# A change to a kernel

A Trainium2 kernel in Tile. Each change is traced through the code before it is run; then its result is given, and at the end why.

## The kernel

This version passes the check below. Parts that the changes do not touch are left out, as marked.

~~~python
from contextlib import ExitStack
from itertools import cycle
import concourse.bass as bass
import concourse.tile as tile
from concourse import mybir
from concourse.masks import make_identity, make_upper_triangular
from concourse._compat import with_exitstack
F32 = mybir.dt.float32
U32 = mybir.dt.uint32
I32 = mybir.dt.int32
AF = mybir.ActivationFunctionType
ALU = mybir.AluOpType
AX = mybir.AxisListType
SP, PE = mybir.EngineType.SP, mybir.EngineType.PE
DVE, POOL = mybir.EngineType.DVE, mybir.EngineType.Pool
ACT = mybir.EngineType.Activation
P = 128
EPS = 1e-5
L2_EPS = 1e-12
TB = 256
TOPK = 2
@with_exitstack
def kernel_body(ctx: ExitStack, tc: tile.TileContext, a: dict, out: bass.AP):
# ... lines 24 to 26 left out
    T, C = x.shape
    H = a["Wg"].shape[1]
    D = C // H
    KC = C // P
    KCONV = a["conv_w"].shape[2]
    HALO = KCONV - 1
    FF = a["Wgate"].shape[1]
    NF = FF // P
    E, _, I = a["w_gate"].shape
    SI = a["sw_gate"].shape[1]
    GU = 2 * I
    WE = KC * GU + 2 * C
    NS = SI // P
    TAIL = SI - NS * P
    NT = TB // P
    NB = T // TB
    NH = NT * H
    NP = NT * TOPK
    assert T % TB == 0 and NT == 2 and KC == 2 and P < I <= 2 * P and TAIL == 64 and E == 8
    ES = T + P
    NR = T * TOPK // P + E - 1
    ROWS = E * ES + E * P
    const = ctx.enter_context(tc.tile_pool(name="const", bufs=1))
    wpool = ctx.enter_context(tc.tile_pool(name="weights", bufs=1))
    act = ctx.enter_context(tc.tile_pool(name="act", bufs=1))
    attention = ExitStack()
    att = attention.enter_context(
        tc.tile_pool(name="attention", bufs=1, side="right", reuse_waits="tile")
    )
    small = ctx.enter_context(tc.tile_pool(name="small", bufs=2))
    ps = ctx.enter_context(tc.tile_pool(name="ps", bufs=2, space=bass.MemoryType.PSUM))
    BANKS = {"A": 2, "B": 1, "M": 3, "S": 1, "D": 1}
    def psum(part):
        return ps.tile([P, 512], F32, tag=part, name=f"ps{part}", bufs=BANKS[part])
    ident = const.tile([P, P], F32, name="ident")
    make_identity(nc, ident)
    ones = const.tile([P, P], F32, name="ones")
    nc.gpsimd.memset(ones, 1.0)
    neg_half = const.tile([P, NT], F32, name="neg_half")
    nc.gpsimd.memset(neg_half, -0.5)
    earlier = const.tile([P, P], F32, name="earlier")
    make_upper_triangular(nc, earlier, diag=False)
    W = C + 2
    zeros = const.tile([P, W], F32, name="zeros")
    nc.gpsimd.memset(zeros, 0.0)
    nc.gpsimd.memset(zeros[:, C : C + 1], float(T * TOPK))
    first_pair_i = const.tile([P, NB * NT], I32, name="first_pair_i")
    nc.gpsimd.iota(first_pair_i, [[P * TOPK, NB * NT]], base=0, channel_multiplier=TOPK)
    first_pair = const.tile([P, NB * NT], F32, name="first_pair")
    count_i = const.tile([P, NR], I32, name="count_i")
    nc.gpsimd.iota(count_i, [[1, NR]], base=0, channel_multiplier=0)
    count = const.tile([P, NR], F32, name="count")
    experts_iota = count[:, 0:E]
    first_rows = const.tile([P, E], F32, name="first_rows")
    block_rows = const.tile([P, NR], F32, name="block_rows")
    xs = tc.dram_tile([ROWS, W], F32, name="xs")
    ys = tc.dram_tile([T * TOPK, C], F32, name="ys")
    def in_tokens(ap, b):
        return ap[b * TB : (b + 1) * TB, :].rearrange("(n p) c -> p n c", p=P)
    x_tiles = {}
    def load_x(b):
        x_tiles[b] = act.tile([P, NT, C], F32, tag="x", name=f"x_{b}", bufs=NB)
        nc.sync.dma_start(x_tiles[b], in_tokens(x, b))
    def in_rows(ap):
        return ap.rearrange("(k p) n -> p k n", p=P)
    first, gate_names = ("ln1w", "ln1b", "conv_b"), ("big", "bog")
    out_names = ("ln2w", "ln2b", "gnw", "gnb")
    setup = [act.tile([P, NT, C], F32, tag="h1", name=f"setup{i}", bufs=3) for i in range(3)]
    in_rows_, gate_rows = setup[0][0 : len(first), 0, :], setup[0][0 : len(gate_names), 1, :]
    bg_row, out_rows = setup[1][0:1, 0, :], setup[1][0 : len(out_names), 1, :]
    r_rows = setup[2][0 : E + 1, 0, :]
    load_x(0)
    for r, nm in enumerate(first):
        nc.scalar.dma_start(in_rows_[r : r + 1, :], a[nm].unsqueeze(0))
    conv_w = const.tile([P, KC, KCONV], F32, name="conv_w")
    nc.scalar.dma_start(conv_w, a["conv_w"].rearrange("(k p) o j -> p k (o j)", p=P))
    warm = const.tile([P, NT], F32, name="warm")
    nc.scalar.activation(warm, neg_half, AF.Silu)
    w_qk = att.tile([P, KC, 2 * C], F32, name="w_qk")
    nc.sync.dma_start(w_qk[:, :, C:], in_rows(a["Wk"]))
    w_v = att.tile([P, KC, C], F32, name="w_v")
    nc.sync.dma_start(w_v, in_rows(a["Wv"]))
    w_io = att.tile([P, KC, 2 * C], F32, name="w_io")
    nc.sync.dma_start(w_io[:, :, 0:C], in_rows(a["Wig"]))
    head_rows = {nm: const.tile([P, D], F32, name=nm) for nm in ("vnw", "vnb", "mnw", "mnb")}
    for r, nm in enumerate(gate_names):
        nc.scalar.dma_start(gate_rows[r : r + 1, :], a[nm].unsqueeze(0))
    bg_raw = const.tile([1, H], F32, name="bg_raw")
    nc.scalar.dma_start(bg_raw, a["bg"].unsqueeze(0))
    for nm in ("vnw", "vnb"):
        nc.scalar.dma_start(head_rows[nm], a[nm].partition_broadcast(P))
    load_x(1)
    w_g_raw = const.tile([P, KC, H], F32, name="w_g_raw")
    nc.sync.dma_start(w_g_raw, in_rows(a["Wg"]))
    nc.sync.dma_start(w_qk[:, :, 0:C], in_rows(a["Wq"]))
    nc.sync.dma_start(w_io[:, :, C:], in_rows(a["Wog"]))
    def load_out_rows():
        for r, nm in enumerate(out_names):
            nc.gpsimd.dma_start(out_rows[r : r + 1, :], a[nm].unsqueeze(0))
    def load_rows():
        for nm in ("mnw", "mnb"):
            nc.gpsimd.dma_start(head_rows[nm], a[nm].partition_broadcast(P))
        nc.gpsimd.dma_start(r_rows[0:E, :], a["router_w"])
        nc.gpsimd.dma_start(r_rows[E : E + 1, :], a["shared_gate_w"].unsqueeze(0))
    w_o = att.tile([P, KC, C], F32, name="w_o")
    nc.sync.dma_start(w_o, in_rows(a["Wo"]))
    load_x(2)
    w_gate = wpool.tile([P, KC, FF], F32, name="w_gate")
    nc.sync.dma_start(w_gate, in_rows(a["Wgate"]))
    w_val = wpool.tile([P, KC, FF], F32, name="w_val")
    nc.sync.dma_start(w_val, in_rows(a["Wval"]))
    w_out = wpool.tile([P, NF, C], F32, name="w_out")
    nc.sync.dma_start(w_out, in_rows(a["Wout"]))
    for b in range(3, NB):
        load_x(b)
    s_gu = wpool.tile([P, KC, (2 * NS + 1) * P], F32, name="s_gu")
# ... lines 143 to 147 left out
    ):
        nc.sync.dma_start(s_gu[:, :, c0:c1], in_rows(src))
    s_down = wpool.tile([P, NS + 1, C], F32, name="s_down")
    nc.sync.dma_start(s_down[:, 0:NS, :], in_rows(a["sw_down"][0 : NS * P, :]))
    nc.sync.dma_start(s_down[0:TAIL, NS, :], a["sw_down"][NS * P :, :])
    cols_a = const.tile([P, KC, len(first)], F32, name="cols_a")
    cols_b = const.tile([P, KC, len(gate_names) + 1], F32, name="cols_b")
    cols_c = const.tile([P, KC, len(out_names)], F32, name="cols_c")
    w_r = const.tile([P, KC, E + 1], F32, name="w_r")
    def to_columns(*groups):
        for src, dst in groups:
            n = src.shape[0]
            pt = psum("S")
            for k in range(KC):
                nc.tensor.transpose(
                    pt[:, k * 16 : k * 16 + n], src[:, k * P : (k + 1) * P], ident[:n, :n]
                )
            nc.vector.tensor_copy(
                dst, pt[:, 0 : KC * 16].rearrange("p (k n) -> p k n", k=KC)[:, :, 0:n]
            )
    (ln1w, ln1b, conv_b), (big_h, bog_h, bg_h), (ln2w, ln2b, gnw, gnb) = (
        [[cols[:, k, r : r + 1] for k in range(KC)] for r in range(cols.shape[2])]
        for cols in (cols_a, cols_b, cols_c)
    )
    w_g = att.tile([P, KC, C], F32, name="w_g")
    wv_sum = const.tile([P, KC * H], F32, name="wv_sum")
    wv_heads = w_v.rearrange("p k (h d) -> p (k h) d", d=D)
    def center_weights():
        nc.vector.tensor_reduce(wv_sum, wv_heads, AX.X, ALU.add)
        nc.vector.scalar_tensor_tensor(
            wv_heads, wv_sum.unsqueeze(2).to_broadcast([P, KC * H, D]), -1.0 / D, wv_heads,
            ALU.mult, ALU.add,
        )
    def spread_decay():
        nc.vector.tensor_copy(
            w_g.rearrange("p k (h r) -> p k h r", r=D),
            w_g_raw.unsqueeze(3).to_broadcast([P, KC, H, D]),
        )
    def vector_columns():
        to_columns((in_rows_, cols_a))
    def gate_columns():
        nc.vector.tensor_copy(
            bg_row.rearrange("o (h r) -> o h r", r=D), bg_raw.unsqueeze(2).to_broadcast([1, H, D])
        )
        to_columns((gate_rows, cols_b[:, :, 0:2]), (bg_row, cols_b[:, :, 2:]))
        nc.vector.tensor_scalar(cols_b, cols_b, 0.5, None, ALU.mult)
    def way_out_columns():
        to_columns((out_rows, cols_c))
        nc.vector.tensor_scalar(cols_c[:, :, 3:], cols_c[:, :, 3:], 0.5, None, ALU.mult)
        nc.vector.tensor_scalar(cols_c[:, :, 2:3], cols_c[:, :, 2:3], 2.0, None, ALU.mult)
    def tables_ready():
        to_columns((r_rows, w_r))
        nc.vector.tensor_copy(count, count_i)
        nc.vector.tensor_scalar(first_rows, experts_iota, float(ES), None, ALU.mult)
        nc.vector.tensor_scalar(block_rows, count, float(P), None, ALU.mult)
        nc.gpsimd.tensor_copy(first_pair, first_pair_i)
        nc.gpsimd.memset(seen, 0.0)
        nc.gpsimd.memset(s_down[TAIL:, NS, :], 0.0)
        nc.gpsimd.memset(shid[TAIL:, NS, :], 0.0)
    def rsqrt(part, y, t):
        w = small.tile(list(t.shape), F32, tag=f"rw{part}{t.shape[1]}", name="rw")
        nc.vector.tensor_scalar(
            y.bitcast(I32), t.bitcast(I32), -0.5, float(0x5F1FFFF9), ALU.mult, ALU.add
        )
        for by, less in ((-0.703952253, 1.68191391), (-0.50000016, 1.50000048)):
            nc.vector.tensor_tensor(w, y, y, ALU.mult)
            nc.vector.scalar_tensor_tensor(w, w, by, t, ALU.mult, ALU.mult)
            nc.vector.scalar_tensor_tensor(y, w, less, y, ALU.add, ALU.mult)
    def stats(part, src):
        nt = src.shape[1]
        st = small.tile([P, nt, 6], F32, tag=f"st{part}", name="ln_st")
        mv = small.tile([P, nt, 2], F32, tag=f"mv{part}", name="ln_mv", bufs=4)
        for n in range(nt):
            nc.vector.bn_stats(st[:, n, :], src[:, n, :])
            nc.vector.bn_aggr(mv[:, n, :], st[:, n, :])
        return mv
    def behind(*engines):
        traced, held = nc.cur_bb.bb.instructions, ExitStack()
        for engine in engines:
            last = next((i for i in reversed(traced) if i.engine == engine), None)
            if last is not None:
                held.enter_context(tc.issue_after(last))
        return held
    def scale_of(part, src):
        mv = stats(part, src)
        nt = src.shape[1]
        rs = small.tile([P, nt], F32, tag=f"rs{part}", name="ln_rs")
        nc.gpsimd.tensor_scalar(rs, mv[:, :, 1], EPS, None, ALU.add)
        nc.gpsimd.tensor_tensor(rs, rs, neg_half[:, 0:nt], ALU.pow)
        return mv, rs
    def normalize(part, dst, src, mv, rs):
        nt = src.shape[1]
        nb = small.tile([P, nt], F32, tag=f"nb{part}", name="ln_nb")
        nc.vector.scalar_tensor_tensor(nb, mv[:, :, 0], -1.0, rs, ALU.mult, ALU.mult)
        for n in range(nt):
            nc.scalar.activation(
                dst[:, n, :], src[:, n, :], AF.Identity, bias=nb[:, n : n + 1],
                scale=rs[:, n : n + 1],
            )
    def heads(t):
        return t.rearrange("p n (h d) -> p (n h) d", d=D)
    def per_head(s):
        return s.unsqueeze(2).to_broadcast([P, NH, D])
    def over_heads(row):
        return row.unsqueeze(1).to_broadcast([P, NH, D])
    def center(dst, src):
        total = small.tile([P, NH], F32, tag="hn_sum", name="hn_sum")
        nc.vector.tensor_reduce(total, heads(src), AX.X, ALU.add)
        nc.vector.scalar_tensor_tensor(
            heads(dst), per_head(total), -1.0 / D, heads(src), ALU.mult, ALU.add
        )
    def squares(part, t):
        sq = att.tile([P, NT, C], F32, tag=f"sq{part}", name="sq", bufs=2)
        nc.scalar.activation(sq, t, AF.Square)
        return sq
    def head_sums(dst, t):
        nc.vector.tensor_reduce(dst, heads(t), AX.X, ALU.add)
    def to_channels(part, src):
        pt = psum(part)
        for k in range(KC):
            for n in range(NT):
                nc.tensor.transpose(
                    pt[:, k * TB + n * P : k * TB + (n + 1) * P], src[:, n, k * P : (k + 1) * P],
                    ident,
                )
        return pt.rearrange("p (k t) -> p k t", k=KC)
    def product(po, lhs, rhs):
        for i in range(len(lhs)):
            nc.tensor.matmul(po, lhs[i], rhs[i], start=(i == 0), stop=(i == len(lhs) - 1))
    def tok(n):
        return slice(n * P, (n + 1) * P)
    live = [{} for _ in range(NB)]
    seen = const.tile([P, 2, E], F32, name="seen")
    shid = act.tile([P, NS + 1, TB], F32, name="shid")
    halo, last = [None], [None]
    def enter(b):
        t, xt = live[b], x_tiles[b]
        def enter_stats():
            mv = stats("L", xt)
            inner = small.tile([P, NT], F32, tag="inner", name=f"inner_{b}", bufs=3)
            va = small.tile([P, NT], F32, tag="va", name=f"va_{b}", bufs=3)
            nc.gpsimd.tensor_scalar(va, mv[:, :, 1], 1.0 + EPS, EPS * EPS, ALU.mult, ALU.add)
            nc.gpsimd.tensor_tensor(inner, va, neg_half, ALU.pow)
            t.update(mv=mv, inner=inner, va=va)
        def enter_back():
            mv, inner, va = t["mv"], t["inner"], t["va"]
            outer = small.tile([P, NT], F32, tag="outer", name=f"outer_{b}")
            nc.gpsimd.tensor_scalar(outer, mv[:, :, 1], EPS, None, ALU.add)
            nc.gpsimd.tensor_tensor(outer, outer, neg_half, ALU.pow)
            back = small.tile([P, NT], F32, tag="back", name=f"back_{b}", bufs=5)
            nc.gpsimd.tensor_tensor(back, va, inner, ALU.mult)
            nc.gpsimd.tensor_tensor(back, back, outer, ALU.mult)
            t.update(back=back)
        def enter_norm():
            ln = att.tile([P, NT, C], F32, tag="ln1", name=f"ln1_{b}", bufs=5)
            normalize("L", ln, xt, t["mv"], t["inner"])
            t.update(ln=ln)
        return enter_stats, enter_back, enter_norm
    def project(b):
        t = live[b]
        banks = cycle("AMAM" if b < 3 else "A")
        ss = {}
        def hT():
            hT_ = att.tile([P, KC, HALO + TB], F32, tag="hT", name=f"hT_{b}", bufs=3)
            if halo[0] is None:
                nc.gpsimd.memset(hT_[:, :, 0:HALO], 0.0)
            else:
                nc.gpsimd.tensor_copy(hT_[:, :, 0:HALO], halo[0][:, :, TB : TB + HALO])
            pt = to_channels(next(banks), t["ln"])
            for k in range(KC):
                nc.scalar.activation(
                    hT_[:, k, HALO:], pt[:, k, :], AF.Identity, bias=ln1b[k], scale=ln1w[k]
                )
            halo[0] = t["hT"] = hT_
        def tap0():
            t["xc"] = att.tile([P, KC, TB], F32, tag="xc", name=f"xc_{b}", bufs=2)
            for k in range(KC):
                nc.scalar.activation(
                    t["xc"][:, k, :], t["hT"][:, k, 0:TB], AF.Identity, bias=conv_b[k],
                    scale=conv_w[:, k, 0:1],
                )
        def tap(k, j):
            def run():
                xc = t["xc"][:, k, :]
                nc.vector.scalar_tensor_tensor(
                    xc, t["hT"][:, k, j : j + TB], conv_w[:, k, j : j + 1], xc, ALU.mult, ALU.add
                )
            run.__name__ = f"tap{j}{k}"
            return run
        def silu():
            nc.scalar.activation(t["xc"], t["xc"], AF.Silu)
        def values(name, w, bufs):
            def run():
                dst = att.tile([P, NT, C], F32, tag=name, name=f"{name}_{b}", bufs=bufs)
                po = psum(next(banks))
                for n in range(NT):
                    c0 = HALO + n * P
                    product(
                        po[:, n * C : (n + 1) * C], [t["hT"][:, k, c0 : c0 + P] for k in range(KC)],
                        [w[:, k, :] for k in range(KC)],
                    )
                nc.scalar.copy(dst, po.rearrange("p (n c) -> p n c", n=NT))
                t[name], t["sq" + name] = dst, squares("A", dst)
            run.__name__ = name
            return run
        def ksum():
            ss["kv"] = small.tile([P, 2, NH], F32, tag="ss", name=f"ss_{b}")
            head_sums(ss["kv"][:, 0, :], t["sqk"])
            nc.vector.tensor_scalar(
                ss["kv"][:, 0, :], ss["kv"][:, 0, :], 4.0, 4.0 * L2_EPS, ALU.mult, ALU.add
            )
        def vsum():
            head_sums(ss["kv"][:, 1, :], t["sqv"])
            nc.vector.tensor_scalar(
                ss["kv"][:, 1, :], ss["kv"][:, 1, :], 1.0 / D, EPS, ALU.mult, ALU.add
            )
            t["rkv"] = small.tile([P, 2 * NH], F32, tag="rkv", name=f"rkv_{b}")
            rsqrt("A", t["rkv"], ss["kv"].rearrange("p j n -> p (j n)"))
        def qsum():
            sq = small.tile([P, NH], F32, tag="ssq", name=f"ssq_{b}")
            head_sums(sq, t["sqq"])
            t["eq"] = small.tile([P, NH], F32, tag="eq", name=f"eq_{b}", bufs=3)
            nc.gpsimd.tensor_scalar(t["eq"], sq, D * EPS, D * EPS * L2_EPS, ALU.mult, ALU.add)
        def vscale():
            v, k_ = t["v"], t["k"]
            nc.vector.tensor_tensor(heads(v), heads(v), per_head(t["rkv"][:, NH:]), ALU.mult)
            nc.vector.tensor_tensor(heads(v), heads(v), over_heads(head_rows["vnw"]), ALU.mult)
            nc.vector.tensor_tensor(heads(v), heads(v), over_heads(head_rows["vnb"]), ALU.add)
            nc.vector.tensor_tensor(heads(k_), heads(k_), per_head(t["rkv"][:, 0:NH]), ALU.mult)
        def vk():
            nc.vector.tensor_tensor(t["v"], t["v"], t["k"], ALU.mult)
        def gate(name, w, off, bias, bufs):
            def run():
                g = att.tile([P, KC, TB], F32, tag=name, name=f"{name}_{b}", bufs=bufs)
                po = psum(next(banks))
                for m in range(KC):
                    c0 = off + m * P
                    product(
                        po[:, m * TB : (m + 1) * TB], [w[:, k, c0 : c0 + P] for k in range(KC)],
                        [t["xc"][:, k, :] for k in range(KC)],
                    )
                for m in range(KC):
                    nc.scalar.activation(
                        g[:, m, :], po[:, m * TB : (m + 1) * TB], AF.Tanh, bias=bias[m], scale=0.5
                    )
                if name == "decay":
                    nc.gpsimd.tensor_scalar(g, g, 0.5, 0.5, ALU.mult, ALU.add)
                t[name] = g
            run.__name__ = name
            return run
        return (
            hT, tap0, *(tap(k, j) for k in range(KC) for j in range(1, KCONV)), silu,
            values("k", w_qk[:, :, C:], 2), ksum, values("v", w_v, 2), vsum,
            values("q", w_qk[:, :, 0:C], 3), qsum, vscale, vk,
            gate("gate_in", w_io, 0, big_h, 2), gate("decay", w_g, 0, bg_h, 2),
            gate("gate_out", w_io, C, bog_h, 4),
        )
    def remember(b):
        t = live[b]
        bank = "S" if b < NB - 1 else "A"
        sm = small.tile([P, NH], F32, tag="sm", name=f"sm_{b}", bufs=2)
        rm = small.tile([P, NH], F32, tag="rm", name=f"rm_{b}", bufs=2)
        def scan():
            u = t["gate_in"]
            nc.vector.scalar_tensor_tensor(
                u, u, 1.0, to_channels(bank, t["v"]), ALU.add, ALU.mult
            )
            mem = att.tile([P, KC, TB], F32, tag="mem", name=f"mem_{b}", bufs=2)
            for k in range(KC):
                nc.vector.tensor_tensor_scan(
                    mem[:, k, :], t["decay"][:, k, :], u[:, k, :],
                    0.0 if last[0] is None else last[0][:, k, TB - 1 : TB], ALU.mult, ALU.add,
                )
            last[0] = t["mem"] = mem
        def memT():
            pt = psum(bank)
            for n in range(NT):
                for k in range(KC):
                    nc.tensor.transpose(
                        pt[:, n * C + k * P : n * C + (k + 1) * P], t["mem"][:, k, tok(n)], ident
                    )
            t["o"] = att.tile([P, NT, C], F32, tag="o", name=f"o_{b}", bufs=2)
            center(t["o"], pt.rearrange("p (n c) -> p n c", n=NT))
            t["sqo"] = squares("B", t["o"])
        def msum():
            head_sums(sm, t["sqo"])
            nc.vector.tensor_scalar(sm, sm, 1.0 / D, EPS, ALU.mult, ALU.add)
            rsqrt("B", rm, sm)
        def oscale():
            o = t["o"]
            nc.vector.tensor_tensor(heads(o), heads(o), per_head(rm), ALU.mult)
            nc.vector.tensor_tensor(heads(o), heads(o), over_heads(head_rows["mnw"]), ALU.mult)
            nc.vector.tensor_tensor(heads(o), heads(o), over_heads(head_rows["mnb"]), ALU.add)
        def oq():
            nc.vector.tensor_tensor(t["o"], t["o"], t["q"], ALU.mult)
            center(t["o"], t["o"])
            t["sqo"] = squares("B", t["o"])
        def osum():
            head_sums(sm, t["sqo"])
            nc.vector.tensor_tensor(sm, sm, t["eq"], ALU.add)
            rsqrt("B", rm, sm)
        def onorm():
            nc.vector.tensor_tensor(heads(t["o"]), heads(t["o"]), per_head(rm), ALU.mult)
        return scan, memT, msum, oscale, oq, osum, onorm
    def leave(b):
        t = live[b]
        def oT():
            pt = to_channels("B", t["o"])
            oT_ = att.tile([P, KC, TB], F32, tag="oT", name=f"oT_{b}", bufs=2)
            for k in range(KC):
                nc.scalar.activation(
                    oT_[:, k, :], pt[:, k, :], AF.Identity, bias=gnb[k], scale=gnw[k]
                )
            nc.vector.scalar_tensor_tensor(oT_, t["gate_out"], 1.0, oT_, ALU.add, ALU.mult)
            t["oT"] = oT_
        def h1():
            po = psum("B")
            h = act.tile([P, NT, C], F32, tag="h1", name=f"h1_{b}", bufs=3)
            for n in range(NT):
                product(
                    po[:, n * C : (n + 1) * C], [t["oT"][:, k, tok(n)] for k in range(KC)],
                    [w_o[:, k, :] for k in range(KC)],
                )
            for n in range(NT):
                nc.vector.scalar_tensor_tensor(
                    h[:, n, :], t["ln"][:, n, :], t["back"][:, n : n + 1],
                    po[:, n * C : (n + 1) * C], ALU.mult, ALU.add,
                )
            t["h1"] = h
        def ln2_stats():
            t["ln2"] = scale_of("B", t["h1"])
        def ln2_norm():
            ln = att.tile([P, NT, C], F32, tag="ln2", name=f"ln2_{b}", bufs=2)
            normalize("B", ln, t["h1"], *t["ln2"])
            t["ln2"] = ln
        def h2T():
            h2T_ = act.tile([P, KC, TB], F32, tag="h2T", name=f"h2T_{b}", bufs=2)
            pt = to_channels("B", t["ln2"])
            for k in range(KC):
                nc.scalar.activation(
                    h2T_[:, k, :], pt[:, k, :], AF.Identity, bias=ln2b[k], scale=ln2w[k]
                )
            t["h2T"] = h2T_
        return oT, h1, ln2_stats, ln2_norm, h2T
    def perceptron(b):
        t = live[b]
        y, h1 = x_tiles[b], t["h1"]
# ... lines 495 to 497 left out
        LAG = 2
        nothing = zeros[:, 0:C].bitcast(mybir.dt.bfloat16)
        nc.tensor.matmul(total, nothing[:, 0:P], nothing, start=True, stop=False)
        def down(f):
            for n in range(NT):
                nc.tensor.matmul(
                    total[:, n * C : (n + 1) * C], hids[f][:, tok(n)], w_out[:, f, :],
                    start=False, stop=(f == NF - 1 and n == NT - 1),
                )
        for f in range(NF):
# ... lines 508 to 510 left out
            hid = act.tile([P, TB], F32, tag="hid", name=f"hid_{b}_{f}", bufs=4)
# ... lines 512 to 525 left out
    KEEP_FROM, LATE_FROM, AHEAD = 4, 5, 3
    NG = 2 * NB
    scatters, returns = [], []
    def apart(inst, others):
        for other in others:
            tc.declare_no_dep(inst, other, reason="every pair and every padding has its own rows")
        others.append(inst)
    def after(inst, others):
        for other in others:
            tc.add_manual_dep(
                inst, other.name,
                mybir.DependencyInfo(mybir.DependencyClass.Sync, mybir.DependencyReason.DATA),
                reason="reads rows that it may have written",
            )
    def route(b):
        t = live[b]
        ln = act.tile([P, NT, W], F32, tag="ln3", name=f"ln3_{b}", bufs=2)
# ... lines 543 to 547 left out
        yT = act.tile([P, KC, TB], F32, tag="yT", name=f"yT_{b}", bufs=NB - KEEP_FROM + 1)
        nc.scalar.copy(yT, to_channels("M", ln))
        yield
        po = psum("M")
# ... lines 552 to 556 left out
        lg = small.tile([P, NT, E + 1], F32, tag="lg", name=f"lg_{b}")
# ... lines 558 to 561 left out
        top = small.tile([P, NT, E], F32, tag="top", name=f"top_{b}")
        idx = small.tile([P, NT, E], U32, tag="idx", name=f"idx_{b}")
# ... lines 564 to 566 left out
        idf = small.tile([P, NT, TOPK], F32, tag="idf", name=f"idf_{b}")
        nc.vector.tensor_copy(idf, idx[:, :, 0:TOPK])
        nc.gpsimd.tensor_copy(ln[:, :, C + 1], idf[:, :, 0])
        mask = small.tile([P, NP, E], F32, tag="mask", name=f"mask_{b}")
# ... lines 571 to 576 left out
        chosen = small.tile([P, NT, E], F32, tag="chosen", name=f"chosen_{b}")
# ... lines 578 to 584 left out
        rank = small.tile([P, NT, E], F32, tag="rank", name=f"rank_{b}")
# ... lines 586 to 589 left out
        at = small.tile([P, NT, TOPK, E], F32, tag="at", name=f"at_{b}")
# ... lines 591 to 595 left out
        rows_f = small.tile([P, NP], F32, tag="rows_f", name=f"rows_f_{b}")
        nc.vector.tensor_reduce(rows_f, at.rearrange("p n j e -> p (n j) e"), AX.X, ALU.add)
        rows = small.tile([P, NP], I32, tag="rows", name=f"rows_{b}")
# ... lines 599 to 607 left out
        th = small.tile([P, NT, 2], F32, tag="th", name=f"th_{b}")
# ... lines 609 to 611 left out
        wt = small.tile([P, NT, 3], F32, tag="wt", name=f"wt_{b}", bufs=NB)
# ... lines 613 to 617 left out
    all_banks = cycle("MAMDBMAS")
    def shared(b, banks=cycle("S")):
        t = live[b]
        rhs = [t["yT"][:, k, :] for k in range(KC)]
        def chunk(c):
            return [s_gu[:, k, c * P : (c + 1) * P] for k in range(KC)]
# ... lines 624 to 652 left out
    def new_part(b):
        part_of[b] = act.tile([P, NT, C], F32, tag="f", name=f"f_{b}", bufs=NB)
        return part_of[b]
# ... lines 656 to 658 left out
    def tables():
        pc = psum("M")
        nc.tensor.matmul(pc[:, 0:E], ones, seen[:, 0, :], start=True, stop=True)
        n_e = small.tile([P, E], F32, tag="n_e", name="n_e", bufs=1)
        nc.vector.tensor_copy(n_e, pc[:, 0:E])
        pad_i = small.tile([P, E], I32, tag="pad_i", name="pad_i", bufs=1)
# ... lines 665 to 667 left out
        full = moe.tile(shape, F32, tag="full", name="full")
# ... lines 669 to 672 left out
        blocks = small.tile([P, E], F32, tag="blocks", name="blocks", bufs=1)
        nc.vector.tensor_reduce(blocks, full, AX.X, ALU.add)
        ends = small.tile([P, E], F32, tag="ends", name="ends", bufs=1)
        nc.vector.tensor_tensor_scan(ends, ones[:, 0:E], blocks, 0.0, ALU.mult, ALU.add)
        shape = [P, NR, E]
        past = moe.tile(shape, F32, tag="past", name="past")
# ... lines 679 to 682 left out
        of = small.tile([P, NR], F32, tag="of", name="of", bufs=1)
        nc.vector.tensor_reduce(of, past, AX.X, ALU.add)
        nc.vector.tensor_tensor(past, past, blocks.unsqueeze(1).to_broadcast(shape), ALU.mult)
        start = small.tile([P, NR], F32, tag="start", name="start", bufs=1)
        nc.vector.tensor_reduce(start, past, AX.X, ALU.add)
        nc.vector.scalar_tensor_tensor(start, start, -float(P), block_rows, ALU.mult, ALU.add)
        row_i = small.tile([P, NR], I32, tag="row_i", name="row_i", bufs=1)
        nc.vector.scalar_tensor_tensor(row_i, of, float(ES), start, ALU.mult, ALU.add)
        off_i = small.tile([P, NR], I32, tag="off_i", name="off_i", bufs=1)
        nc.vector.tensor_scalar(off_i, of, float(E - 1), float(WE), ALU.min, ALU.mult)
        return pad_i, row_i, off_i, of
    why = "counted on the chip from masks, and within the tables' sizes by their construction"
    def number(ap, engine, most):
        return nc.values_load(
            ap, engines=(engine,), min_val=0, max_val=most, skip_runtime_bounds_check_because=why
        )
    def fill(pad_i):
        for e in range(E):
            at = number(pad_i[0:1, e : e + 1], SP, ROWS - P)
            apart(nc.sync.dma_start(xs[bass.ds(at, P), :], zeros).ins, scatters)
    def routed(i, row_i, off_i, of):
        at = number(row_i[0:1, i : i + 1], SP, ROWS - P)
        xb = moe.tile([P, W], F32, tag="xb", name=f"xb_{i}", bufs=4)
        after(nc.sync.dma_start(xb, xs[bass.ds(at, P), :]).ins, scatters)
        pt = psum("A")
        for k in range(KC):
            nc.tensor.transpose(pt[:, tok(k)], xb[:, tok(k)], ident)
        xT = moe.tile([P, KC, P], F32, tag="xT", name=f"xT_{i}", bufs=2)
        nc.vector.tensor_copy(xT, pt[:, 0 : KC * P].rearrange("p (k t) -> p k t", k=KC))
        pair = small.tile([P, 1], I32, tag="pair", name=f"pair_{i}", bufs=5)
# ... lines 713 to 716 left out
        off = number(off_i[0:1, i : i + 1], PE, (E - 1) * WE)
        po = psum("M")
        product(
            po[:, 0:GU], [xT[:, k, :] for k in range(KC)],
            [m_w[:, bass.ds(off + k * GU, GU)] for k in range(KC)],
        )
        h = padded[:, i % 2, :]
        nc.scalar.activation(h[:, 0:I], po[:, 0:I], AF.Silu)
        nc.vector.tensor_tensor(h[:, 0:I], h[:, 0:I], po[:, I:GU], ALU.mult)
        yield
        pt = psum("B")
        for k in range(2):
            nc.tensor.transpose(pt[:, tok(k)], h[:, tok(k)], ident)
        hT = moe.tile([P, 2, P], F32, tag="hT", name=f"hT_{i}", bufs=2)
        nc.scalar.copy(hT, pt[:, 0 : 2 * P].rearrange("p (k t) -> p k t", k=2))
        yield
        po = psum("D")
        product(
            po[:, 0:C], [hT[:, 0, :], hT[:, 1, :]],
            [m_w[:, bass.ds(off + KC * GU + k * C, C)] for k in range(2)],
        )
        yb = moe.tile([P, C], F32, tag="yb", name=f"yb_{i}", bufs=2)
        nc.scalar.copy(yb, po[:, 0:C])
        inst = nc.gpsimd.indirect_dma_start(
            out=ys, out_offset=bass.IndirectOffsetOnAxis(ap=pair, axis=0), in_=yb, in_offset=None,
            bounds_check=T * TOPK - 1, oob_is_err=False,
        ).ins
        apart(inst, returns)
    def fetch(b):
        g = [moe.tile([P, NT, C], F32, tag="g", name=f"g{n}_{b}", bufs=NG) for n in range(NT)]
        for n in range(NT):
            r0 = (b * NT + n) * P * TOPK
            pairs = ys[r0 : r0 + P * TOPK, :].rearrange("(p j) c -> p j c", j=TOPK)
            after(nc.sync.dma_start(g[n], pairs).ins, returns)
        return g
    def combine(b, n, g):
        f_ = part_of[b][:, n, :]
        for j in range(TOPK):
            share = live[b]["wt"][:, n, j : j + 1]
            if b >= LATE_FROM and not j:
                nc.scalar.activation(f_, g[n][:, j, :], AF.Copy, scale=share)
            else:
                nc.vector.scalar_tensor_tensor(f_, g[n][:, j, :], share, f_, ALU.mult, ALU.add)
    def finish(b, halves):
        scales = [(hs, *scale_of("R", part_of[b][:, hs, :])) for hs in halves]
        yield
        for hs, mv, rs in scales:
            f_ = part_of[b][:, hs, :]
            normalize("R", f_, f_, mv, rs)
            nc.vector.tensor_tensor(f_, f_, x_tiles[b][:, hs, :], ALU.add)
            nc.sync.dma_start(in_tokens(y_out, b)[:, hs, :], f_)
    def finish_last(b, n):
        f_ = part_of[b][:, n : n + 1, :]
        mv, rs = scale_of("R", f_)
        nc.vector.tensor_scalar(f_[:, 0, :], f_[:, 0, :], mv[:, 0, 0:1], None, ALU.subtract)
        nc.vector.scalar_tensor_tensor(
            f_[:, 0, :], f_[:, 0, :], rs[:, 0:1], x_tiles[b][:, n, :], ALU.mult, ALU.add
        )
        nc.sync.dma_start(in_tokens(y_out, b)[:, n : n + 1, :], f_)
    def evenly(n):
        return [(s + 0.5) * NF / n for s in range(n)]
    places = {
        "enter_stats": -4.4, "enter_back": -4.3, "enter_norm": -3.4,
        "hT": 0.2, "tap0": 0.3, "silu": 0.31, "k": 1.2, "ksum": 1.21, "v": 1.4, "vsum": 1.41,
        "q": 2.2, "qsum": 2.21, "vscale": 3.3, "vk": 4.3, "gate_in": 3.5, "decay": 4.5,
        "gate_out": 5.5,
        "scan": 8.5, "memT": 10.1, "msum": 10.11, "oscale": 11.1, "oq": 12.3, "osum": 12.31,
        "onorm": 12.32,
        "oT": 16.6, "h1": 18.6, "ln2_stats": 18.8, "ln2_norm": 19.6, "h2T": 21.2,
    }
    places.update({f"tap{j}{k}": 0.3 + 0.001 * (k * KCONV + j) for k in range(KC) for j in range(1, KCONV)})
    runs = (
        (perceptron, 3, (*range(NF), 7.8, 7.9, 8.6)),
        (route, 4, (1.4, 2.0, 4.2, 5.2, 5.3, 9.2, 10.2, 10.3)),
        (shared, NB, evenly(NS + 4)),
    )
    last_route = (1.4, 2.0, 5.6, 6.6, 6.7, 7.9, 7.9, 7.9)
    by_name = {}
    for b in range(NB):
        for part in (enter, project, remember, leave):
            for run in part(b):
                by_name[run.__name__, b] = run
    for run in (
        center_weights, spread_decay, gate_columns, way_out_columns, load_out_rows, load_rows, vector_columns,
        tables_ready,
    ):
        by_name[run.__name__, 0] = run
    opening = """
        enter_stats enter_norm vector_columns center_weights hT tap0 enter_stats:1
        tap10 tap20 tap30 tap11 tap21 tap31 k silu v spread_decay ksum enter_norm:1 q load_out_rows
        gate_columns gate_in decay enter_stats:2 vsum hT:1 tap0:1 load_rows enter_back vscale vk gate_out scan
        qsum k:1 tap10:1 tap20:1 way_out_columns memT ksum:1 tap30:1 tap11:1 v:1 enter_back:1 msum enter_norm:2
        oscale oq q:1 hT:2 tap21:1 tap31:1 silu:1 osum onorm vsum:1 k:2 gate_in:1 oT tap0:2 decay:1 enter_back:2
        h1 gate_out:1 ln2_stats qsum:1 v:2 ln2_norm ksum:2 vscale:1 h2T q:2 vk:1 tables_ready
    """
    for line in opening.split():
        name, b = line.rsplit(":", 1) if ":" in line else (line, "0")
        with behind(DVE, POOL, ACT, PE):
            by_name.pop((name, int(b)))()
    def behind_all(run):
        with behind(DVE, POOL):
            run()
    for b in range(NB):
        if ("enter_stats", b) in by_name:
            by_name["enter_stats", b] = lambda run=by_name["enter_stats", b]: behind_all(run)
    steps = [(b * NF + places[name], 0, run) for (name, b), run in by_name.items() if name in places]
    for order, (part, first, at) in enumerate(runs):
        for b in range(KEEP_FROM if part is shared else NB):
            run = shared(b, cycle("SAA")) if part is shared else part(b)
            for place in last_route if part is route and b == NB - 1 else at:
                place = min(place, 7.9) if b == NB - 1 else place
                steps.append(((b + first) * NF + place, order + 1, lambda run=run: next(run, None)))
    steps.sort(key=lambda s: s[:2])
    closed = False
    for place, _, run in steps:
        if place >= (NB + 2) * NF and not closed:
            closed = True
            attention.close()
            moe = ctx.enter_context(
                tc.tile_pool(name="experts", bufs=1, side="right", reuse_waits="tile")
            )
            m_w = moe.tile([P, E * WE], F32, name="m_w")
            m_we = m_w.rearrange("p (e w) -> p e w", e=E)
            nc.gpsimd.memset(m_we[:, :, KC * GU + C :], 0.0)
            for k in range(KC):
                for j, nm in enumerate(("w_gate", "w_up")):
                    c0 = k * GU + j * I
                    nc.sync.dma_start(
                        m_we[:, :, c0 : c0 + I], a[nm][:, k * P : (k + 1) * P, :].rearrange("e p i -> p e i")
                    )
            nc.sync.dma_start(
                m_we[:, :, KC * GU : KC * GU + C], a["w_down"][:, 0:P, :].rearrange("e p h -> p e h")
            )
            nc.sync.dma_start(
                m_we[0 : I - P, :, KC * GU + C :], a["w_down"][:, P:, :].rearrange("e p h -> p e h")
            )
        run()
    pad_i, row_i, off_i, of = tables()
# ... lines 855 to 858 left out
    padded = moe.tile([P, 2, C], F32, name="padded")
    nc.gpsimd.memset(padded[:, :, I:], 0.0)
    late = {b: shared(b, all_banks) for b in range(LATE_FROM, NB)}
    for _ in range(AHEAD):
        next(late[LATE_FROM])
    blocks = [routed(i, row_i, off_i, of) for i in range(NR)]
    for i in range(NR + 3):
        for lag in range(4):
            if 0 <= i - lag < NR:
                next(blocks[i - lag], None)
    order = (5, 0, 1, 6, 2, 3, 7, 4)
    for b in range(LATE_FROM, NB):
        new_part(b)
    fetched = {b: fetch(b) for b in order}
    jobs = []
    ends = []
    for b in order:
# ... lines 876 to 879 left out
        if b < LATE_FROM:
            run = finish(b, [slice(0, NT)])
            ends += [lambda run=run: next(run, None)] * 2
    jobs = iter(jobs + ends)
    def work():
        next(jobs, lambda: None)()
# ... lines 886 to 896 left out
_ATTN = [
# ... lines 898 to 901 left out
_FFN = [
    "router_w", "w_gate", "w_up", "w_down", "sw_gate", "sw_up", "sw_down", "shared_gate_w",
]
_INS = {f"L0_attn_{n}": n for n in _ATTN} | {f"L0_ffn_{n}": n for n in _FFN}
_OUT_SHAPE = (1, 2048, 256)
def kernel(**inputs):
# ... lines 908 to 912 left out
    for name, short in _INS.items():
        v = _np.ascontiguousarray(inputs[name])
        arrays[f"in_{name}_dram"] = v
        args[short] = nc.dram_tensor(
            f"in_{name}_dram", v.shape, mybir.dt.from_np(v.dtype), kind="ExternalInput"
        ).ap()
    out = nc.dram_tensor("out_dram", _OUT_SHAPE, F32, kind="ExternalOutput").ap()
# ... lines 920 to 924 left out
~~~

## The check

Each version is built for the chip and then run in the instruction-level simulator with its race detector on. The run must end, and the outputs must be finite and agree with the reference within bounds. A version can fail by a data race, a semaphore race, a deadlock, NaN or inf, wrong values, a read of memory that it has not written, or a refusal by the build. The simulator fills memory that was never written with NaN and refuses most reads of bytes that still belong to an earlier tile. Tile gives a tile its slot at its first write; tiles of one tag take their slots in the order in which the code first writes them, while other ready work may be reordered; a deadlock over slots is found when the kernel is built.

## Change 1, to the kernel above

~~~diff
--- before.py
+++ after.py
@@ -81,6 +81,13 @@
     block_rows = const.tile([P, NR], F32, name="block_rows")
     xs = tc.dram_tile([ROWS, W], F32, name="xs")
     ys = tc.dram_tile([T * TOPK, C], F32, name="ys")
+    def behind(*engines):
+        traced, held = nc.cur_bb.bb.instructions, ExitStack()
+        for engine in engines:
+            last = next((i for i in reversed(traced) if i.engine == engine), None)
+            if last is not None:
+                held.enter_context(tc.issue_after(last))
+        return held
     def in_tokens(ap, b):
         return ap[b * TB : (b + 1) * TB, :].rearrange("(n p) c -> p n c", p=P)
     x_tiles = {}
@@ -95,13 +102,16 @@
     in_rows_, gate_rows = setup[0][0 : len(first), 0, :], setup[0][0 : len(gate_names), 1, :]
     bg_row, out_rows = setup[1][0:1, 0, :], setup[1][0 : len(out_names), 1, :]
     r_rows = setup[2][0 : E + 1, 0, :]
+    warm = const.tile([P, NT], F32, name="warm")
+    nc.vector.memset(warm, 0.0)
+    nc.scalar.activation(warm, warm, AF.Silu)
     load_x(0)
+    loads = ExitStack()
+    loads.enter_context(behind(ACT))
     for r, nm in enumerate(first):
         nc.scalar.dma_start(in_rows_[r : r + 1, :], a[nm].unsqueeze(0))
     conv_w = const.tile([P, KC, KCONV], F32, name="conv_w")
     nc.scalar.dma_start(conv_w, a["conv_w"].rearrange("(k p) o j -> p k (o j)", p=P))
-    warm = const.tile([P, NT], F32, name="warm")
-    nc.scalar.activation(warm, neg_half, AF.Silu)
     w_qk = att.tile([P, KC, 2 * C], F32, name="w_qk")
     nc.sync.dma_start(w_qk[:, :, C:], in_rows(a["Wk"]))
     w_v = att.tile([P, KC, C], F32, name="w_v")
@@ -113,11 +123,12 @@
         nc.scalar.dma_start(gate_rows[r : r + 1, :], a[nm].unsqueeze(0))
     bg_raw = const.tile([1, H], F32, name="bg_raw")
     nc.scalar.dma_start(bg_raw, a["bg"].unsqueeze(0))
-    for nm in ("vnw", "vnb"):
-        nc.scalar.dma_start(head_rows[nm], a[nm].partition_broadcast(P))
+    loads.close()
     load_x(1)
     w_g_raw = const.tile([P, KC, H], F32, name="w_g_raw")
     nc.sync.dma_start(w_g_raw, in_rows(a["Wg"]))
+    for nm in ("vnw", "vnb"):
+        nc.sync.dma_start(head_rows[nm], a[nm].partition_broadcast(P))
     nc.sync.dma_start(w_qk[:, :, 0:C], in_rows(a["Wq"]))
     nc.sync.dma_start(w_io[:, :, C:], in_rows(a["Wog"]))
     def load_out_rows():
@@ -169,6 +180,12 @@
         [[cols[:, k, r : r + 1] for k in range(KC)] for r in range(cols.shape[2])]
         for cols in (cols_a, cols_b, cols_c)
     )
+    BY_PE = (1, 2)
+    diagonal = [act.tile([P, KCONV, P], F32, tag="f", name=f"diagonal{k}", bufs=NB) for k in range(KC)]
+    def diagonals():
+        for k in range(KC):
+            for j in range(KCONV):
+                nc.gpsimd.tensor_scalar(diagonal[k][:, j, :], ident, conv_w[:, k, j : j + 1], None, ALU.mult)
     w_g = att.tile([P, KC, C], F32, name="w_g")
     wv_sum = const.tile([P, KC * H], F32, name="wv_sum")
     wv_heads = w_v.rearrange("p k (h d) -> p (k h) d", d=D)
@@ -221,13 +238,6 @@
             nc.vector.bn_stats(st[:, n, :], src[:, n, :])
             nc.vector.bn_aggr(mv[:, n, :], st[:, n, :])
         return mv
-    def behind(*engines):
-        traced, held = nc.cur_bb.bb.instructions, ExitStack()
-        for engine in engines:
-            last = next((i for i in reversed(traced) if i.engine == engine), None)
-            if last is not None:
-                held.enter_context(tc.issue_after(last))
-        return held
     def scale_of(part, src):
         mv = stats(part, src)
         nt = src.shape[1]
@@ -256,8 +266,9 @@
         nc.vector.scalar_tensor_tensor(
             heads(dst), per_head(total), -1.0 / D, heads(src), ALU.mult, ALU.add
         )
+    SQ = {"A": 3, "B": 2}
     def squares(part, t):
-        sq = att.tile([P, NT, C], F32, tag=f"sq{part}", name="sq", bufs=2)
+        sq = att.tile([P, NT, C], F32, tag=f"sq{part}", name="sq", bufs=SQ[part])
         nc.scalar.activation(sq, t, AF.Square)
         return sq
     def head_sums(dst, t):
@@ -299,7 +310,7 @@
             nc.gpsimd.tensor_tensor(back, back, outer, ALU.mult)
             t.update(back=back)
         def enter_norm():
-            ln = att.tile([P, NT, C], F32, tag="ln1", name=f"ln1_{b}", bufs=5)
+            ln = att.tile([P, NT, C], F32, tag="ln1", name=f"ln1_{b}", bufs=4)
             normalize("L", ln, xt, t["mv"], t["inner"])
             t.update(ln=ln)
         return enter_stats, enter_back, enter_norm
@@ -336,6 +347,18 @@
             return run
         def silu():
             nc.scalar.activation(t["xc"], t["xc"], AF.Silu)
+        def conv():
+            po = psum(next(banks))
+            for k in range(KC):
+                product(
+                    po[:, k * TB : (k + 1) * TB], [diagonal[k][:, j, :] for j in range(KCONV)],
+                    [t["hT"][:, k, j : j + TB] for j in range(KCONV)],
+                )
+            t["xc"] = att.tile([P, KC, TB], F32, tag="xc", name=f"xc_{b}", bufs=2)
+            for k in range(KC):
+                nc.scalar.activation(
+                    t["xc"][:, k, :], po[:, k * TB : (k + 1) * TB], AF.Silu, bias=conv_b[k]
+                )
         def values(name, w, bufs):
             def run():
                 dst = att.tile([P, NT, C], F32, tag=name, name=f"{name}_{b}", bufs=bufs)
@@ -361,6 +384,7 @@
             nc.vector.tensor_scalar(
                 ss["kv"][:, 1, :], ss["kv"][:, 1, :], 1.0 / D, EPS, ALU.mult, ALU.add
             )
+        def vroot():
             t["rkv"] = small.tile([P, 2 * NH], F32, tag="rkv", name=f"rkv_{b}")
             rsqrt("A", t["rkv"], ss["kv"].rearrange("p j n -> p (j n)"))
         def qsum():
@@ -396,8 +420,9 @@
             run.__name__ = name
             return run
         return (
-            hT, tap0, *(tap(k, j) for k in range(KC) for j in range(1, KCONV)), silu,
-            values("k", w_qk[:, :, C:], 2), ksum, values("v", w_v, 2), vsum,
+            hT,
+            *([conv] if b in BY_PE else [tap0, *(tap(k, j) for k in range(KC) for j in range(1, KCONV)), silu]),
+            values("k", w_qk[:, :, C:], 2), ksum, values("v", w_v, 2), vsum, vroot,
             values("q", w_qk[:, :, 0:C], 3), qsum, vscale, vk,
             gate("gate_in", w_io, 0, big_h, 2), gate("decay", w_g, 0, bg_h, 2),
             gate("gate_out", w_io, C, bog_h, 4),
@@ -777,7 +802,7 @@
         return [(s + 0.5) * NF / n for s in range(n)]
     places = {
         "enter_stats": -4.4, "enter_back": -4.3, "enter_norm": -3.4,
-        "hT": 0.2, "tap0": 0.3, "silu": 0.31, "k": 1.2, "ksum": 1.21, "v": 1.4, "vsum": 1.41,
+        "hT": 0.2, "tap0": 0.3, "silu": 0.31, "k": 1.2, "ksum": 1.21, "v": 1.4, "vsum": 1.41, "vroot": 1.42, "conv": 0.3,
         "q": 2.2, "qsum": 2.21, "vscale": 3.3, "vk": 4.3, "gate_in": 3.5, "decay": 4.5,
         "gate_out": 5.5,
         "scan": 8.5, "memT": 10.1, "msum": 10.11, "oscale": 11.1, "oq": 12.3, "osum": 12.31,
@@ -797,17 +822,17 @@
             for run in part(b):
                 by_name[run.__name__, b] = run
     for run in (
-        center_weights, spread_decay, gate_columns, way_out_columns, load_out_rows, load_rows, vector_columns,
+        center_weights, spread_decay, gate_columns, way_out_columns, load_out_rows, load_rows, vector_columns, diagonals,
         tables_ready,
     ):
         by_name[run.__name__, 0] = run
     opening = """
-        enter_stats enter_norm vector_columns center_weights hT tap0 enter_stats:1
-        tap10 tap20 tap30 tap11 tap21 tap31 k silu v spread_decay ksum enter_norm:1 q load_out_rows
-        gate_columns gate_in decay enter_stats:2 vsum hT:1 tap0:1 load_rows enter_back vscale vk gate_out scan
-        qsum k:1 tap10:1 tap20:1 way_out_columns memT ksum:1 tap30:1 tap11:1 v:1 enter_back:1 msum enter_norm:2
-        oscale oq q:1 hT:2 tap21:1 tap31:1 silu:1 osum onorm vsum:1 k:2 gate_in:1 oT tap0:2 decay:1 enter_back:2
-        h1 gate_out:1 ln2_stats qsum:1 v:2 ln2_norm ksum:2 vscale:1 h2T q:2 vk:1 tables_ready
+        enter_stats enter_norm vector_columns center_weights hT tap0 enter_stats:1 gate_columns
+        tap10 tap20 tap30 tap11 tap21 tap31 k silu enter_norm:1 v spread_decay ksum q load_out_rows diagonals
+        gate_in decay vsum vroot hT:1 vscale vk enter_stats:2 gate_out scan enter_norm:2
+        k:1 qsum memT ksum:1 v:1 enter_back load_rows msum q:1 vsum:1 oscale conv:1 hT:2 oq
+        gate_in:1 qsum:1 osum decay:1 onorm gate_out:1 k:2 way_out_columns oT vroot:1 ksum:2 v:2 enter_back:1
+        h1 vscale:1 q:2 ln2_stats vsum:2 vk:1 ln2_norm conv:2 h2T enter_back:2 tables_ready
     """
     for line in opening.split():
         name, b = line.rsplit(":", 1) if ":" in line else (line, "0")
~~~

### Trace

1. The diff, hunk by hunk.
- `behind` moves up, with its body unchanged.
- `warm` is now set by `nc.vector.memset` and activated in place. `loads` puts the early scalar-queue DMAs behind that ACT instruction.
- `vnw`/`vnb` loads go to `nc.sync`.
- New `BY_PE = (1, 2)`, two `diagonal` tiles [P, KCONV, P] in `act` tag "f", and `diagonals()` on gpsimd.
- Tag sqA goes 2→3 slots, tag ln1 5→4.
- New `conv` (bank from `banks`, tile `xc`). `vroot` is split off `vsum`.
- `places` gains `vroot` and `conv`, the name list gains `diagonals`, and `opening` is reordered.

2. Warm and `loads`. Is `warm` read before it is written? `nc.vector.memset(warm, 0.0)` writes it first, and Tile orders the ACT read after it. `behind(ACT)` finds the activation as last ACT instruction, and the following scalar DMAs get an edge to it. The activation needs only the memset, so no edge returns from a DMA. `behind` needs only `nc` and `tc`; the line setting `nc` is left out (24 to 26), but `nc.gpsimd` is already used above the new place. `loads.close()` runs before `load_x(1)`.

3. `vnw`/`vnb`. The first reader is `vscale` of b=0, run in the opening after the sync DMAs are traced. The reader is a traced RAW dependency on the DMA, whichever queue issues it.

4. `diagonals`. Operands: `ident` [128,128] in SBUF, pointer scalar `conv_w[:, k, j:j+1]`, output SBUF. No PSUM operand, so GpSimd is legal. `conv_w` comes by scalar DMA and `ident` by `make_identity`, both traced earlier. The opening has `load_out_rows diagonals` long before `conv:1`. All 4 taps × 2 k are written: 8 blocks, and `conv` reads exactly j = 0..3, k = 0,1. KCONV is 4, as the opening's `tap10 tap20 tap30` shows.

5. Tag "f". Each diagonal is 4·128·4 = 2048 bytes, and f_b is 2·256·4 = 2048 bytes, so the tag does not grow. NB = 2048/256 = 8 slots, now for 10 tiles. The diagonals take slots 1 and 2, and f_0..f_5 the other six. Tile f_6 needs a slot of the tag released, such as a diagonal's. The last reader is `conv:2`, inside the opening, before any `steps` entry and before `new_part` for late blocks. Could a diagonal be needed later? For b ≥ 3 `project` lists `tap0`, the taps and `silu`, so no. The slot wait is satisfiable.

6. `conv` arithmetic. matmul gives lhsT.T @ rhs. With lhsT = diag(w[:, j]), output row c is w[c,j]·hT[c, t+j], summed over j, then `AF.Silu` with bias `conv_b`. The tap path computes conv_b + Σ w_j·hT[t+j], then Silu, the same value. The largest slice is j=3: 3..259, and hT has HALO+TB = 259 columns. Halo columns are copied from `halo[0]`, and the body is written by ACT. A zero of the diagonal multiplies other partitions, but all 128 hold finite data, so no 0·NaN arises.

7. PSUM in `conv`. po is 512 fp32, one bank. Group k=0 takes columns 0:256 with start on j=0 and stop on j=3, then k=1 starts at 256:512. Does the second start harm group 0? The Trainium skill's PSUM page says a first-matmul flag clears bits, not data, over the bank. Group 0 is already complete, so its sums stay. ACT reads follow through Tile's bank dependency.

8. Bank rotation. b=1: hT A, k M, v A, q M, conv A, gate_in M, decay A, gate_out M. b=2 likewise, with its gates falling in `steps` at 19.5, 20.5, 21.5 (NF taken as 8; FF is not printed, but the 7.8/7.9 places agree). Each function reads its own bank before returning, so no bank is held across steps here. The perceptron begins at 24.

9. xc, two slots. xc_0 is last read in `gate_out` of b=0, before `conv:1`. xc_1 uses slot 2 and `gate_out:1` reads it before `conv:2`. xc_2 takes slot 1. xc_3 needs xc_1 free: free. `gate_in:1`, `decay:1`, `gate_out:1` all follow `conv:1`. `k:1` precedes it but reads only hT.

10. sqA, three slots, traced as written: k0, v0, (ksum0), q0, (vsum0), k1 onto k0: free. Then (qsum0, ksum1), v1 onto v0: free; q1 onto q0: freed by `qsum`. (vsum1, qsum1) precede k2 onto k1: free. Then v2 onto v1, q2 onto q1: free. `vsum:2` is in the opening and `qsum:2` at 18.21, before k3 at 25.2. No slot cycle.

11. ln1, four slots. ln_b is first written at 8b−3.4 and last read by `h1` at 8b+18.6. ln_4 (28.6) wants the slot of ln_0, read by h1:0 in the opening. ln_5 at 36.6 wants ln_1, read at 26.6. ln_7 at 52.6 wants ln_3, read at 42.6. The reduced count is enough. The attention pool nets +2048 −2048 bytes.

12. `vroot`. ss tag has two slots: ksum0…vroot0, ksum1…vroot1, then ksum:2. `vroot:2` runs at 17.42, before `vscale:2` at 19.3. For b ≥ 3, 1.41 then 1.42. Both halves of `ss` are written by then. rkv_0 is read by `vscale` before rkv_2 is written.

13. Setup tiles, tag h1. `gate_columns` now writes `bg_row` before `load_out_rows` writes `out_rows`. Does first-write order break? setup1 merely gets its slot from DVE; setup2 follows at `load_rows`, and h1_0 comes later. h1_0 reuses setup0, whose readers `vector_columns` and `gate_columns` are earlier. h1_1 needs `way_out_columns` and h1_2 `tables_ready`, both in the opening.

14. Producers in the new opening. `gate_columns` < `gate_in`; `spread_decay` < `decay`; `center_weights` < `v`; `vk` < `scan`; `qsum` < `osum`; `load_rows` < `oscale`; `way_out_columns` < `oT`; `enter_back` < `h1`; `enter_norm:2` < `hT:2`; `load_rows` < `tables_ready`. hT:1, then hT:2, keep the halo chain. mvL has 4 slots and inner/va 3, with every `enter_back` up to 2 in the opening. k_2 and v_2 reuse k_0 and v_0, read by `vk` and `scan`.

15. Names. Every popped key exists: `conv` for 1 and 2, `vroot` for 0 and 1, `diagonals` for 0. No tap or silu of 1 or 2 is popped. What remains has a place, and the unplaced helpers are all popped.

16. Forecast: no fault was found. The riskiest access is the reuse of the diagonals' "f" slots by f_6 and f_7. It is closed by `conv:2` in `opening`, the last reader, preceding them all. Space is unchanged and operands are legal. A pass is expected.

Verdict before the run: it passes the check (chance of passing: 88 in 100).

### Result

The version passed the check.

## Why change 1 passed

A near version deadlocked:

~~~text
DeadlockException: Deadlock detected!
Tile psD_1040 (needed by I-1041, InstMatmult from kernel.py::505) is waiting for a slot of tag 'D' of pool 'ps' (bufs=1); all of that tag's slots are held by psD_744.
Tile sq_471 (needed by I-472, InstActivation from kernel.py::266) is waiting for a slot of tag 'sqA' of pool 'attention' (bufs=2); all of that tag's slots are held by sq_440, sq_462.
If the tiles on a line above must be live at the same time, raise bufs= for their tag or give some of them another tag.
  line 925, in kernel: with tile.TileContext(nc) as tc:
~~~

From that version to this one (the hunks that bear on the fault; 8 others are left out):

~~~diff
--- before.py
+++ after.py
@@ -261,5 +267,5 @@
             heads(dst), per_head(total), -1.0 / D, heads(src), ALU.mult, ALU.add
         )
-    SQ = {"A": 2, "B": 2}
+    SQ = {"A": 3, "B": 2}
     def squares(part, t):
         sq = att.tile([P, NT, C], F32, tag=f"sq{part}", name="sq", bufs=SQ[part])
@@ -809,9 +829,9 @@
     opening = """
         enter_stats enter_norm vector_columns center_weights hT tap0 enter_stats:1 gate_columns
-        tap10 tap20 tap30 tap11 tap21 tap31 k silu enter_norm:1 v spread_decay ksum q load_out_rows
-        gate_in decay vsum hT:1 tap0:1 enter_stats:2 vscale vk gate_out scan enter_norm:2
-        k:1 qsum tap10:1 tap20:1 memT ksum:1 v:1 hT:2 tap30:1 tap11:1 load_rows enter_back q:1 msum
-        oscale k:2 v:2 oq vsum:1 tap21:1 tap31:1 silu:1 osum q:2 onorm way_out_columns enter_back:1 oT
-        gate_in:1 tap0:2 h1 decay:1 gate_out:1 ln2_stats qsum:1 ln2_norm ksum:2 vscale:1 h2T vk:1 enter_back:2 tables_ready
+        tap10 tap20 tap30 tap11 tap21 tap31 k silu enter_norm:1 v spread_decay ksum q load_out_rows diagonals
+        gate_in decay vsum vroot hT:1 vscale vk enter_stats:2 gate_out scan enter_norm:2
+        k:1 qsum memT ksum:1 v:1 enter_back load_rows msum q:1 vsum:1 oscale conv:1 hT:2 oq
+        gate_in:1 qsum:1 osum decay:1 onorm gate_out:1 k:2 way_out_columns oT vroot:1 ksum:2 v:2 enter_back:1
+        h1 vscale:1 q:2 ln2_stats vsum:2 vk:1 ln2_norm conv:2 h2T enter_back:2 tables_ready
     """
     for line in opening.split():
~~~

The riskiest place is tag sqA, where `behind(DVE, POOL, ACT, PE)` adds engine-order edges to slot waits.

The near opening ran `q:1 msum oscale k:2 v:2 oq vsum:1 ... osum`, with qsum:1 and ksum:2 later still. Counting ids back from I-472 makes sq_471 the square of v:2, sq_462 that of k:2 and sq_440 that of q:1, so both slots are held. Their readers are ksum:2 and qsum:1. Both are queued on DVE behind osum. osum reads the square that oq issues on ACT, and that square is queued behind I-472. I-472 waits for the slot, which closes the cycle. vsum:1 escapes because it waits only on oq's DVE work, so k:2 could take the slot of v:1.

Now the opening reads `gate_in:1 qsum:1 osum ... k:2 ... ksum:2 v:2 ... q:2`. Before each square, the readers of all earlier squares, or of all but one, are already traced. Recounted, two slots would suffice in that order (not run); `"A": 3` adds slack. The psD line is likely downstream of the same stall.

The rule comes from the message and from the `issue_after` edges in the code.

On a chip. No chip run of this version is shown, and a pass in the simulator leaves that open.

The trace in hindsight. The forecast was right. Step 10 decided it: it walked the sqA squares against their readers and found "No slot cycle", which the pass confirms. It did not carry the ACT and DVE edges of `behind`, but with the readers traced first no such edge runs backward. Step 8 rests on a guessed NF of 8. Step 2 rests on a left-out line for `nc`, and step 5 on partly left-out `shared` for the timing of the f tiles. The result settles the doubts about the diagonals' slots, ln1 at four slots and the completed PSUM group in `conv` for the checker only.

To carry over. When an opening order is rewritten under per-engine issue edges, walk each small tag: before every new tile, check that a slot's last reader is not queued, through another engine's edge, behind that tile's own writer.
